# A change to a kernel

A Trainium2 kernel in Tile for eight cores. Each change is traced through the code before it is run; then its result is given, and at the end why.

## The inputs

From the reference program:

~~~python
kernel_name = 'mk_perceiver_d1_seqx_r4_9c0083'
~~~

The reference program's inputs, by name, type and shape, before any split over the cores:

~~~text
x: bfloat16 [2, 256, 256]
ctx_1024: bfloat16 [2, 4096, 256]
L0_xattn_w_q: bfloat16 [256, 1024]
L0_xattn_w_k: bfloat16 [256, 1024]
L0_xattn_w_v: bfloat16 [256, 1024]
L0_xattn_w_o: bfloat16 [1024, 256]
L0_attn_Wq: bfloat16 [256, 1024]
L0_attn_Wkv: bfloat16 [256, 2048]
L0_attn_Wo: bfloat16 [1024, 256]
L0_attn_pre_proj: bfloat16 [16, 16]
L0_attn_post_proj: bfloat16 [16, 16]
L0_attn_mem_k: bfloat16 [16, 16, 64]
L0_attn_mem_v: bfloat16 [16, 16, 64]
L0_ffn_w_gate: bfloat16 [768, 256]
L0_ffn_w_up: bfloat16 [768, 256]
L0_ffn_w_down: bfloat16 [256, 768]
~~~

## The kernel

This version passes the check below.

~~~python
from concourse import bass, mybir
from concourse.libnrt import (
    PhysicalAddress,
    get_dma_mask_from_physical,
    logical_to_physical_core_id,
)
BF = mybir.dt.bfloat16
F32 = mybir.dt.float32
I16 = mybir.dt.int16
U16 = mybir.dt.uint16
ALU = mybir.AluOpType
ACTF = mybir.ActivationFunctionType
AX = mybir.AxisListType
POOL = mybir.EngineType.Pool
ALL8 = [list(range(8))]
QMAX = 32767.0
SAFE = 60.0
def input_shard_spec():
    grp = ("core_b", "hbm")
    all8 = ("core_a", "core_b", "hbm")
    return {
        "x": ("core_a", None, None),
        "ctx_1024": ("core_a", "hbm", None),
        "L0_xattn_w_q": (None, grp),
        "L0_xattn_w_k": (None, grp),
        "L0_xattn_w_v": (None, grp),
        "L0_ffn_w_gate": (all8, None),
        "L0_ffn_w_up": (all8, None),
        "L0_ffn_w_down": (all8, None),
    }
def _peers(arm):
    me = arm.logical % 8
    base = arm.logical - me
    out = []
    for r in range(8):
        phys = logical_to_physical_core_id(base + r, arm.node_id_4, trn_type="TRN2")
        out.append((r, phys, PhysicalAddress.from_phys(phys)))
    return me, int(arm) % 128, out
def _engine_sets(src, peers, wanted):
    legal = {r: get_dma_mask_from_physical(src, phys) for r, phys, _ in peers if r in wanted}
    far = [r for r in wanted if legal[r] != 0xFFFF]
    near = [r for r in wanted if legal[r] == 0xFFFF]
    masks, taken = {}, 0
    if far:
        per = max(1, 8 // max(len(far), 1)) if near else 8 // len(far)
        pool = [e for e in range(16) if legal[far[0]] >> e & 1]
        for k, r in enumerate(far):
            m = sum(1 << e for e in pool[k * per : (k + 1) * per])
            masks[r] = m
            taken |= m
    if near:
        pool = [e for e in range(16) if not taken >> e & 1]
        per = len(pool) // len(near)
        for k, r in enumerate(near):
            masks[r] = sum(1 << e for e in pool[k * per : (k + 1) * per])
    return masks
def _transfer(mask, src, dst, pa, sem):
    return bass.RemoteDMATransfer(
        dma_engine_mask=mask,
        srcs=[src],
        dsts=[bass.Dst(dst, rid=pa.rid, pnc=pa.pnc, write_sem=sem)],
    )
def kernel(tc, ins, outs):
    nc = tc.nc
    out = outs[0]
    x = ins["x"]
    ctx = ins["ctx_1024"]
    V, S, T, G, SP = nc.vector, nc.scalar, nc.tensor, nc.gpsimd, nc.sync
    r_v = V.partition_id() % 4
    r_sp = SP.partition_id() % 4
    with tc.sbuf_pool(name="main", bufs=1) as mp:
        ctxn = mp.tile([128, 16, 256], BF, name="ctxn")
        cv = ctx[0].rearrange("(p c) d -> p c d", c=16)
        xt = mp.tile([128, 2, 256], BF, name="xt")
        wq = mp.tile([128, 2, 256], BF, name="wq")
        wk = mp.tile([128, 2, 256], BF, name="wk")
        wv = mp.tile([128, 2, 256], BF, name="wv")
        SP.dma_start(out=xt[:], in_=x[0].rearrange("(c p) d -> p c d", p=128))
        S.dma_start(out=ctxn[:, 0:4, :], in_=cv[:, 0:4, :])
        SP.dma_start(out=wk[:], in_=ins["L0_xattn_w_k"][:, :].rearrange("(c p) n -> p c n", p=128))
        S.dma_start(out=ctxn[:, 4:8, :], in_=cv[:, 4:8, :])
        SP.dma_start(out=wq[:], in_=ins["L0_xattn_w_q"][:, :].rearrange("(c p) n -> p c n", p=128))
        SP.dma_start(out=ctxn[:, 8:12, :], in_=cv[:, 8:12, :])
        SP.dma_start(out=ctxn[:, 12:16, :], in_=cv[:, 12:16, :])
        SP.dma_start(out=wv[:], in_=ins["L0_xattn_w_v"][:, :].rearrange("(c p) n -> p c n", p=128))
        wgu = mp.tile([96, 2, 256], BF, name="wgu")
        SP.dma_start(out=wgu[:, 0, :], in_=ins["L0_ffn_w_gate"][:, :])
        SP.dma_start(out=wgu[:, 1, :], in_=ins["L0_ffn_w_up"][:, :])
        wdn = mp.tile([32, 768], BF, name="wdn")
        SP.dma_start(out=wdn[:], in_=ins["L0_ffn_w_down"][:, :])
        idb = mp.tile([128, 128], BF, name="idb")
        G.memset(idb[:], 0.0)
        G.affine_select(out=idb[:], in_=idb[:], compare_op=ALU.not_equal, fill=1.0, base=0,
                        pattern=[[-1, 128]], channel_multiplier=1)
        mhalf = mp.tile([128, 2], F32, name="mhalf")
        G.memset(mhalf[:], -0.5)
        pid4 = mp.tile([128, 4], F32, name="pid4")
        pid1 = mp.tile([128, 1], F32, name="pid1")
        G.memset(pid4[:], 0.0)
        V.tensor_copy(pid1[:], pid4[:, bass.ds(r_v, 1)])
        warm = mp.tile([128, 2], F32, name="warm")
        S.activation(warm[:], mhalf[:], ACTF.Exp)
        VA = mp.tile([128, 32, 4, 65], BF, name="VA")
        ctxT = mp.tile([128, 4, 2, 512], BF, name="ctxT")
        ctxR = [mp.tile([128, 2, 2, 512], BF, name=f"ctxR{h}") for h in range(2)]
        def layernorm(src, dst, tag):
            p, n = src[0].shape[0], len(src)
            st = mp.tile([p, n, 6], F32, name=f"st{tag}")
            mv = mp.tile([p, n, 2], F32, name=f"mv{tag}")
            ve = mp.tile([p, n], F32, name=f"ve{tag}")
            rs = mp.tile([p, n], F32, name=f"rs{tag}")
            for k in range(n):
                V.bn_stats(out=st[:, k, :], in_=src[k])
                V.bn_aggr(out=mv[:, k, :], in_=st[:, k, :])
            V.tensor_scalar(ve[:], mv[:, :, 1], 1e-5, None, ALU.add)
            G.tensor_tensor(rs[:], ve[:], mhalf[0:p, 0:n], ALU.pow)
            def apply(k):
                V.tensor_scalar(dst[k], src[k], mv[:, k, 0:1], rs[:, k : k + 1], ALU.subtract, ALU.mult)
            return apply
        KT = mp.tile([128, 2, 4096], BF, name="KT")
        qT = mp.tile([128, 2, 256], BF, name="qT")
        xn = mp.tile([128, 2, 256], BF, name="xn")
        xnT = mp.tile([128, 2, 256], BF, name="xnT")
        on = mp.tile([128, 2, 4, 64], BF, name="on")
        oT = [mp.tile([128, 2, 128], BF, name=f"oT{t}") for t in range(2)]
        wTg = mp.tile([128, 4, 96], BF, name="wTg")
        wTd = mp.tile([128, 6, 32], BF, name="wTd")
        oT_all = [mp.tile([128, 4, 2, 128], BF, name=f"oT_all{t}") for t in range(2)]
        wt_all_gu = mp.tile([128, 4, 8, 96], BF, name="wt_all_gu")
        wt_all_d = mp.tile([128, 8, 6, 32], BF, name="wt_all_d")
        mx_all = mp.tile([4, 8], F32, name="mx_all")
        mh_all = mp.tile([1, 8], F32, name="mh_all")
        yall = mp.tile([64, 8, 256], BF, name="yall")
        sg = mp.tile([96, 2, 8], F32, name="sg")
        rg = mp.tile([96, 2, 8], F32, name="rg")
        tg = mp.tile([96, 2, 8, 32], F32, name="tg")
        qg = mp.tile([96, 2, 8, 32], I16, name="qg")
        dg = mp.tile([96, 2, 8, 32], BF, name="dg")
        sd = mp.tile([32, 24], F32, name="sd")
        rd = mp.tile([32, 24], F32, name="rd")
        td = mp.tile([32, 24, 32], F32, name="td")
        qd = mp.tile([32, 24, 32], I16, name="qd")
        dd = mp.tile([32, 24, 32], BF, name="dd")
        wgv = wgu[:].rearrange("p t (b e) -> p t b e", e=32)
        wdv0 = wdn[:].rearrange("p (b e) -> p b e", e=32)
        sgb, rgb = (t[:].unsqueeze(3).broadcast_to([96, 2, 8, 32]) for t in (sg, rg))
        sdb, rdb = (t[:].unsqueeze(2).broadcast_to([32, 24, 32]) for t in (sd, rd))
        deq = [
            lambda: V.tensor_reduce(sg[:], wgv, AX.X, ALU.max, apply_absolute_value=True),
            lambda: V.tensor_reduce(sd[:], wdv0, AX.X, ALU.max, apply_absolute_value=True),
            lambda: (V.tensor_scalar(sg[:], sg[:], 1.0 / 7.0, 1e-12, ALU.mult, ALU.max),
                     V.tensor_scalar(sd[:], sd[:], 1.0 / 7.0, 1e-12, ALU.mult, ALU.max),
                     V.reciprocal(rg[:], sg[:]), V.reciprocal(rd[:], sd[:])),
            lambda: G.tensor_tensor(tg[:], wgv, rgb, ALU.mult),
            lambda: G.tensor_tensor(td[:], wdv0, rdb, ALU.mult),
            lambda: V.tensor_scalar(qg[:], tg[:], 7.0, -8.0, ALU.min, ALU.max),
            lambda: V.tensor_scalar(qd[:], td[:], 7.0, -8.0, ALU.min, ALU.max),
            lambda: V.tensor_tensor(dg[:], qg[:], sgb, ALU.mult),
            lambda: V.tensor_tensor(dd[:], qd[:], sdb, ALU.mult),
        ]
        wo = mp.tile([128, 8, 256], BF, name="wo")
        aWq = mp.tile([128, 2, 1024], BF, name="aWq")
        aWkv = mp.tile([128, 2, 2048], BF, name="aWkv")
        aWo = mp.tile([128, 8, 256], BF, name="aWo")
        preE = mp.tile([128, 16], BF, name="preE")
        postE = mp.tile([128, 16], BF, name="postE")
        memk = mp.tile([16, 16, 64], BF, name="memk")
        memv = mp.tile([128, 16, 64], BF, name="memv")
        xown = mp.tile([64, 256], BF, name="xown")
        idf = mp.tile([128, 128], F32, name="idf")
        KT2 = mp.tile([128, 8, 272], BF, name="KT2")
        V2 = mp.tile([96, 3, 1024], BF, name="V2")
        xT2 = mp.tile([128, 2, 272], BF, name="xT2")
        Qbd = mp.tile([128, 8, 8, 4, 8], BF, name="Qbd")
        Pm = mp.tile([128, 8, 288], BF, name="Pm")
        m8 = mp.tile([128, 8], F32, name="m8")
        BDpre = mp.tile([128, 16, 8], BF, name="BDpre")
        BDpost = mp.tile([128, 16, 8], BF, name="BDpost")
        m8s = mp.tile([128, 8], F32, name="m8s")
        i4 = mp.tile([128, 8], F32, name="i4")
        c4 = mp.tile([128, 8], F32, name="c4")
        q4 = mp.tile([128, 1], F32, name="q4")
        tpos = mp.tile([128, 35], F32, name="tpos")
        cm = mp.tile([128, 35], BF, name="cm")
        cmask = mp.tile([128, 32], BF, name="cmask")
        gate = []
        late = mybir.DependencyInfo(mybir.DependencyClass.Sync, mybir.DependencyReason.DATA)
        def late_pool():
            G.memset(memv[:], 0.0)
            G.tensor_copy(idf[:], idb[:])
            G.memset(yall[:], 0.0)
            G.memset(xT2[:, :, 0:16], 0.0)
            G.memset(Qbd[:], 0.0)
            G.memset(Pm[:], 0.0)
            G.iota(i4[:], pattern=[[4, 8]], base=0, channel_multiplier=0, allow_small_or_imprecise_dtypes=True)
            G.iota(tpos[:], pattern=[[1, 35]], base=-3, channel_multiplier=0, allow_small_or_imprecise_dtypes=True)
        def late_dma(**kw):
            tc.add_manual_dep(SP.dma_start(**kw).ins, gate[3].ins.name, late, reason="behind the ctx exchange")
        def late_loads():
            late_dma(out=wo[:], in_=ins["L0_xattn_w_o"][:, :].rearrange("(c p) n -> p c n", p=128))
            late_dma(out=aWq[:], in_=ins["L0_attn_Wq"][:, :].rearrange("(c p) n -> p c n", p=128))
            late_dma(out=aWkv[:], in_=ins["L0_attn_Wkv"][:, :].rearrange("(c p) n -> p c n", p=128))
            late_dma(out=aWo[:], in_=ins["L0_attn_Wo"][:, :].rearrange("(c p) n -> p c n", p=128))
            pre, post = ins["L0_attn_pre_proj"], ins["L0_attn_post_proj"]
            for src, dst in ((pre, preE), (post, postE)):
                late_dma(out=dst[:], in_=src[:, :].unsqueeze(1).broadcast_to([16, 8, 16]))
            late_dma(out=memk[:], in_=ins["L0_attn_mem_k"][:, :, :].rearrange("h m d -> m h d"))
            late_dma(out=memv[0:16, :, :], in_=ins["L0_attn_mem_v"][:, :, :].rearrange("h m d -> m h d"))
            late_dma(
                out=xown[:],
                in_=x[0].rearrange("(i r) d -> r i d", r=4)[bass.ds(r_sp, 1), :, :].rearrange("o i d -> (o i) d"),
            )
        def late_constants():
            V.tensor_reduce(m8[:], idf[:].rearrange("p (h i) -> p i h", i=8), AX.X, ALU.add)
            V.tensor_scalar(m8s[:], m8[:], 0.125, None, ALU.mult)
            m8sb = m8s[:].unsqueeze(1).broadcast_to([128, 16, 8])
            m8b = m8[:].unsqueeze(1).broadcast_to([128, 16, 8])
            G.tensor_tensor(BDpre[:], preE[:].unsqueeze(2).broadcast_to([128, 16, 8]), m8sb, ALU.mult)
            G.tensor_tensor(BDpost[:], postE[:].unsqueeze(2).broadcast_to([128, 16, 8]), m8b, ALU.mult)
            V.tensor_tensor(c4[:], i4[:], m8[:], ALU.mult)
            V.tensor_reduce(q4[:], c4[:], AX.X, ALU.add)
        def late_constants2(bank):
            V.tensor_scalar(cm[:], tpos[:], q4[:], -1e30, ALU.is_gt, ALU.mult)
            V.tensor_copy(cmask[:], cm[:, bass.ds(3 - r_v, 32)])
            mk = bank.tile([128, 8, 16], BF, name="pj", tag="pj")
            for c in range(8):
                T.transpose(mk[:, c, :], memk[:, 2 * c : 2 * c + 2, :], idb[0:16, 0:16])
            V.tensor_copy(KT2[:, :, 0:16], mk[:])
        with (
            tc.psum_pool(name="ps_sc", bufs=2) as psc,
            tc.psum_pool(name="ps_acc", bufs=1) as pacc,
            tc.psum_pool(name="ps_pj", bufs=2) as ppj,
            tc.sbuf_pool(name="ptp", bufs=4) as ptp,
        ):
            kmx = mp.tile([128, 24], F32, name="kmx")
            kjunk = mp.tile([128, 2, 512], BF, name="kjunk")
            kbd = mp.tile([128, 2], BF, name="kbd")
            qabs = mp.tile([128, 2, 256], BF, name="qabs")
            okc = mp.tile([128, 1], F32, name="okc")
            okj = mp.tile([128, 8], F32, name="okj")
            one1 = mp.tile([128, 1], F32, name="one1")
            flag = mp.tile([1, 1], mybir.dt.int32, name="flag")
            def bound_keys():
                G.memset(kbd[:], 0.0)
                for hf in range(2):
                    sl = slice(64 * hf, 64 * hf + 64)
                    V.tensor_reduce(kbd[sl, hf : hf + 1], kmx[sl, :], AX.X, ALU.max, apply_absolute_value=True)
            def bound_check():
                bd = ppj.tile([128, 8], F32, name="pj", tag="pj")
                for q in range(2):
                    for pr in range(2):
                        o = 4 * q + 2 * pr
                        T.matmul(bd[:, o : o + 2], lhsT=qabs[:, pr, 128 * q : 128 * q + 128], rhs=kbd[:],
                                 start=True, stop=True, skip_group_check=True)
                V.tensor_scalar(okj[:], bd[:], 8.0 * SAFE, None, ALU.is_le, ALU.add, accum_out=okc[:])
            def bound_flag():
                tot = ppj.tile([1, 1], F32, name="pj", tag="pj")
                T.matmul(tot[:], lhsT=okc[:], rhs=one1[:], start=True, stop=True)
                V.tensor_scalar(flag[:], tot[:], 1023.5, None, ALU.is_lt)
            def exact_softmax():
                ks = mp.tile([128, 4096], BF, name="ks")
                vs = mp.tile([128, 32, 65], BF, name="vs")
                qs = mp.tile([128, 128], BF, name="qs")
                ax = mp.tile([128, 8, 65], F32, name="ax")
                mj = mp.tile([128, 4], F32, name="mj")
                nm = mp.tile([128, 1], F32, name="nm")
                hm = mp.tile([128, 2], F32, name="hm")
                G.memset(hm[:], 0.0)
                for hf in range(2):
                    G.memset(hm[64 * hf : 64 * hf + 64, hf : hf + 1], 1.0)
                def score_block(j):
                    sc = psc.tile([128, 1024], F32, name="sc", tag="sc")
                    for b in range(2):
                        T.matmul(sc[:, 512 * b : 512 * b + 512], lhsT=qs[:],
                                 rhs=ks[:, 1024 * j + 512 * b : 1024 * j + 512 * b + 512],
                                 start=True, stop=True, skip_group_check=True)
                    return sc
                with tc.For_i(0, 8) as i:
                    pr, pq = i // 4, i // 2
                    hf = i % 2
                    V.tensor_scalar(qs[:], qT[:].rearrange("p a (q n) -> p (a q) n", q=2)[:, bass.ds(pq, 1), :]
                                    .rearrange("p o n -> p (o n)"), hm[:, bass.ds(hf, 1)], None, ALU.mult)
                    V.tensor_copy(ks[:], KT[:, bass.ds(pr, 1), :].rearrange("p o n -> p (o n)"))
                    V.tensor_copy(vs[:], VA[:, :, bass.ds(pr * 2 + hf, 1), :].rearrange("p c o e -> p c (o e)"))
                    pa = ppj.tile([128, 65], F32, name="pj", tag="pj")
                    for j in range(4):
                        V.tensor_reduce(mj[:, j : j + 1], score_block(j)[:], AX.X, ALU.max)
                    V.tensor_reduce(nm[:], mj[:], AX.X, ALU.max)
                    V.tensor_scalar(nm[:], nm[:], -0.125, None, ALU.mult)
                    for j in range(4):
                        sc = score_block(j)
                        pe = ptp.tile([128, 1024], BF, name="pt", tag="pt")
                        S.activation(pe[:], sc[:], ACTF.Exp, bias=nm[:], scale=0.125)
                        tp = ppj.tile([128, 1024], BF, name="pj", tag="pj")
                        for c in range(8):
                            T.transpose(tp[:, 128 * c : 128 * c + 128], pe[:, 128 * c : 128 * c + 128], idb[:])
                        pt = ptp.tile([128, 1024], BF, name="pt", tag="pt")
                        V.tensor_copy(pt[:], tp[:])
                        for c in range(8):
                            T.matmul(pa[:], lhsT=pt[:, 128 * c : 128 * c + 128], rhs=vs[:, 8 * j + c, :],
                                     start=(j == 0 and c == 0), stop=(j == 3 and c == 7))
                    V.tensor_copy(ax[:, bass.ds(i, 1), :].rearrange("p o n -> p (o n)"), pa[:])
                for q in range(2):
                    for pr in range(2):
                        V.tensor_copy(acc[q][:, 2 * pr : 2 * pr + 2, :], ax[:, 4 * pr + 2 * q : 4 * pr + 2 * q + 2, :])
            def unit_src(u):
                h, o = u // 2, u % 2
                t = ctxT[:, h, :, :] if h < 4 else ctxR[(h - 4) // 2][:, h % 2, :, :]
                return lambda k, a, n: t[:, k, 256 * o + a : 256 * o + a + n]
            def k_proj(u):
                src = unit_src(u)
                kp = ppj.tile([128, 2, 256], F32, name="pj", tag="pj")
                for pr in range(2):
                    for k in range(2):
                        T.matmul(kp[:, pr, :], lhsT=wk[:, k, 128 * pr : 128 * pr + 128], rhs=src(k, 0, 256),
                                 start=k == 0, stop=k == 1)
                gate.append(V.tensor_scalar(KT[:, :, 256 * u : 256 * u + 256], kp[:], 1.0, None, ALU.mult, ALU.max,
                                            accum_out=kmx[:, u : u + 1]))
            def key_min(u):
                if u % 2:
                    V.tensor_scalar(kjunk[:], KT[:, :, 256 * u - 256 : 256 * u + 256], 1.0, None, ALU.mult, ALU.min,
                                    accum_out=kmx[:, 16 + u // 2 : 17 + u // 2])
            def v_proj(u, evac):
                src = unit_src(u)
                vp = ppj.tile([128, 2, 4, 64], F32, name="pj", tag="pj")
                for c in range(2):
                    for k in range(2):
                        T.matmul(vp[:, c, :, :], lhsT=src(k, 128 * c, 128), rhs=wv[:, k, :], start=k == 0, stop=k == 1)
                evac(VA[:, 2 * u : 2 * u + 2, :, 0:64], vp[:])
            acc = [pacc.tile([128, 4, 65], F32, name=f"acc{q}") for q in range(2)]
            pts = {}
            def scores(ch):
                sc = psc.tile([128, 2, 2, 256], F32, name="sc", tag="sc")
                for pr in range(2):
                    for hf in range(2):
                        T.matmul(sc[:, hf, pr, :],
                                 lhsT=KT[64 * hf : 64 * hf + 64, pr, 128 * ch : 128 * ch + 128],
                                 rhs=qT[64 * hf : 64 * hf + 64, pr, :], start=True, stop=True,
                                 skip_group_check=True)
                pt = ptp.tile([128, 2, 2, 256], BF, name="pt", tag="pt")
                S.activation(pt[:], sc[:], ACTF.Exp, scale=0.125)
                pts[ch] = pt
            def pv(ch, qs=(0, 1)):
                pt = pts[ch]
                for q in qs:
                    for pr in range(2):
                        for hf in range(2):
                            h = 2 * pr + hf
                            T.matmul(acc[q][:, h, :], lhsT=pt[:, hf, pr, 128 * q : 128 * q + 128], rhs=VA[:, ch, h, :],
                                     start=(ch == 0 and h == 0), stop=(ch == 31), skip_group_check=True)
            def ctx_transpose(h, tp):
                for c in range(4):
                    for k in range(2):
                        T.transpose(tp[:, k, 128 * c : 128 * c + 128],
                                    ctxn[:, 4 * h + c, 128 * k : 128 * k + 128], idb[:])
            sched = {mybir.EngineType.PE, mybir.EngineType.DVE, mybir.EngineType.Activation}
            with tc.manual_schedule(engines=sched):
                xn_apply = layernorm([xt[:, k, :] for k in range(2)], [xn[:, k, :] for k in range(2)], "x")
                tq = psc.tile([128, 2, 2, 512], BF, name="sc", tag="sc")
                ctx_transpose(0, tq[:, 0, :, :])
                S.copy(ctxT[:, 0, :, :], tq[:, 0, :, :])
                xn_apply(0)
                xn_apply(1)
                tp = ppj.tile([128, 2, 256], BF, name="pj", tag="pj")
                for t in range(2):
                    for k in range(2):
                        T.transpose(tp[:, k, 128 * t : 128 * t + 128], xn[:, t, 128 * k : 128 * k + 128], idb[:])
                V.tensor_copy(xnT[:], tp[:])
                k_proj(0)
                qp = ppj.tile([128, 2, 256], F32, name="pj", tag="pj")
                for pr in range(2):
                    for k in range(2):
                        T.matmul(qp[:, pr, :], lhsT=wq[:, k, 128 * pr : 128 * pr + 128], rhs=xnT[:, k, :],
                                 start=k == 0, stop=k == 1)
                S.copy(qT[:], qp[:])
                ctx_transpose(1, tq[:, 1, :, :])
                V.tensor_copy(ctxT[:, 1, :, :], tq[:, 1, :, :])
                k_proj(1)
            def keep_warm(dst, n):
                for _ in range(n):
                    T.matmul(dst, lhsT=idb[:, 0 : dst.shape[0]], rhs=KT[:, 0, 0:512], start=True, stop=True,
                             skip_group_check=True)
            def unit(u):
                scores(2 * u)
                if u >= 14:
                    pv(2 * u - 2)
                scores(2 * u + 1)
                if u == 15:
                    bound_flag()
                if u < 2:
                    tp = ppj.tile([128, 2, 512], BF, name="pj", tag="pj")
                    ctx_transpose(2 + u, tp[:])
                    V.tensor_copy(ctxT[:, 2 + u, :, :], tp[:])
                if u + 2 < 16:
                    k_proj(u + 2)
                if 0 < u < 14:
                    pv(2 * u - 2)
                v_proj(u, S.copy if u < 10 and u % 2 else V.tensor_copy)
                if u > 0:
                    pv(2 * u - 1)
                if u == 2:
                    late_loads()
                    S.activation(qabs[:], qT[:], ACTF.Abs)
                if u > 1 and deq:
                    deq.pop(0)()
                if u == 2:
                    key_min(1)
                if u > 0 and u + 2 < 16:
                    key_min(u + 2)
            G.memset(VA[:, :, :, 64:65], 1.0)
            with tc.manual_schedule(engines=sched):
                unit(0)
                unit(1)
            with tc.collective(replica_groups=ALL8, shared_outs=[ctxR[0][:], ctxR[1][:]], sems=2, stream="c") as cc:
                for arm in tc.SwitchCoreId([POOL], n=256):
                    me, src, peers = _peers(arm)
                    _, phys, pa = peers[me ^ 1]
                    mask = get_dma_mask_from_physical(src, phys)
                    for h in range(2):
                        cc.remote_dma_fused([
                            _transfer(mask, ctxT[:, 2 * h : 2 * h + 2, :, :], ctxR[h][:], pa, cc.sems[h].sem)])
                for h in range(2):
                    cc.wait_inc(cc.sems[h], 16, acquire=[ctxR[h][:]])
            G.memset(one1[:], 1.0)
            late_pool()
            with tc.manual_schedule(engines=sched):
                for u in range(2, 16):
                    unit(u)
                    if u == 11:
                        tp = ppj.tile([128, 576], BF, name="pj", tag="pj")
                        for t in range(2):
                            for k in range(2):
                                T.transpose(tp[:, 96 * (2 * t + k) : 96 * (2 * t + k) + 96],
                                            dg[:, t, 4 * k : 4 * k + 4, :], idb[0:96, 0:96])
                        for k in range(6):
                            T.transpose(tp[:, 384 + 32 * k : 384 + 32 * k + 32], dd[:, 4 * k : 4 * k + 4, :],
                                        idb[0:32, 0:32])
                        V.tensor_copy(wTg[:], tp[:, 0:384].rearrange("p (t e) -> p t e", e=96))
                        V.tensor_copy(wTd[:], tp[:, 384:576].rearrange("p (t e) -> p t e", e=32))
                    if u == 9:
                        late_constants()
                    if u == 10:
                        late_constants2(ppj)
                    if u == 13:
                        bound_keys()
                    if u == 14:
                        bound_check()
                for q in range(2):
                    pv(30, (q,))
                    pv(31, (q,))
            unsafe = nc.values_load(flag[0:1, 0:1], min_val=0, max_val=1)
            with tc.If(unsafe > 0):
                exact_softmax()
            with tc.manual_schedule(engines=sched):
                rden = mp.tile([128, 2, 4], F32, name="rden")
                for q in range(2):
                    V.reciprocal(rden[:, q, :], acc[q][:, :, 64])
                    V.tensor_tensor(on[:, q, :, :], acc[q][:, :, 0:64],
                                    rden[:, q, :].unsqueeze(2).broadcast_to([128, 4, 64]), ALU.mult)
                dm = psc.tile([128, 1024], F32, name="sc", tag="sc")
                keep_warm(dm[:, 0:512], 1)
                for q in range(2):
                    tp = ppj.tile([128, 2, 128], BF, name="pj", tag="pj")
                    for pr in range(2):
                        T.transpose(tp[:, pr, :], on[:, q, 2 * pr : 2 * pr + 2, :], idb[:])
                    (V.tensor_copy if q else S.copy)(oT[q][:], tp[:])
        with tc.collective(replica_groups=ALL8, shared_outs=[wt_all_gu[:], wt_all_d[:]], sems=1, stream="w") as cc:
            (rw,) = cc.sems
            inc = 0
            for arm in tc.SwitchCoreId([POOL], n=256):
                me, src, peers = _peers(arm)
                masks = _engine_sets(src, peers, range(8))
                for t in range(4):
                    cc.remote_dma_fused([
                        _transfer(masks[r], wTg[:, t, :], wt_all_gu[:, t, me, :], pa, rw.sem) for r, _, pa in peers])
                cc.remote_dma_fused([
                    _transfer(masks[r], wTd[:], wt_all_d[:, me, :, :], pa, rw.sem) for r, _, pa in peers])
            cc.wait_inc(rw, 5 * 16, acquire=[wt_all_gu[:], wt_all_d[:]])
        with tc.collective(replica_groups=ALL8, shared_outs=[oT_all[0][:], oT_all[1][:]], sems=2, stream="o") as cc:
            for arm in tc.SwitchCoreId([POOL], n=256):
                me, src, peers = _peers(arm)
                mine = [r for r in range(8) if r // 4 == me // 4]
                masks = _engine_sets(src, peers, mine)
                for t in range(2):
                    cc.remote_dma_fused([
                        _transfer(masks[r], oT[t][:], oT_all[t][:, me % 4, :, :], pa, cc.sems[t].sem)
                        for r, _, pa in peers if r in mine])
            for t in range(2):
                cc.wait_inc(cc.sems[t], 16, acquire=[oT_all[t][:]])
        with tc.psum_pool(name="ps_x2", bufs=1) as px2, tc.psum_pool(name="ps2", bufs=7) as p2:
            def bank(shape, dt=F32):
                return p2.tile(shape, dt, name="bk", tag="bk")
            oTo = mp.tile([128, 8, 64], BF, name="oTo")
            xTo = mp.tile([128, 2, 64], BF, name="xTo")
            x1n = mp.tile([128, 2, 256], BF, name="x1n")
            negm = mp.tile([128, 8], F32, name="negm")
            ssum = mp.tile([128, 8], F32, name="ssum")
            rsum = mp.tile([128, 8], F32, name="rsum")
            BDg = mp.tile([128, 8, 128], BF, name="BDg")
            AT = mp.tile([96, 3, 8, 128], BF, name="AT")
            oT2 = [mp.tile([128, 4, 64], BF, name=f"oT2{i}") for i in range(2)]
            x2p = px2.tile([64, 256], F32, name="x2p")
            def k_half(t, i, evac):
                kp = bank([128, 4, 128])
                for c4 in range(4):
                    for k in range(2):
                        c = 4 * i + c4
                        T.matmul(kp[:, c4, :], lhsT=aWkv[:, k, 128 * c : 128 * c + 128],
                                 rhs=xT2[:, k, 16 + 128 * t : 144 + 128 * t], start=k == 0, stop=k == 1)
                evac(KT2[:, 4 * i : 4 * i + 4, 16 + 128 * t : 144 + 128 * t], kp[:])
            def v_block(jc, n):
                m = (96, 96, 80)[jc]
                vp = bank([96, 512])
                if jc == 0:
                    T.matmul(vp[0:m, :], lhsT=idb[:, 0:96], rhs=memv[:, 8 * n : 8 * n + 8, :], start=True, stop=False)
                for k in range(2):
                    T.matmul(vp[0:m, :], lhsT=xT2[:, k, 96 * jc : 96 * jc + m],
                             rhs=aWkv[:, k, 1024 + 512 * n : 1024 + 512 * n + 512],
                             start=(k == 0 and jc > 0), stop=k == 1)
                return lambda evac: evac(V2[0:m, jc, 512 * n : 512 * n + 512], vp[0:m, :])
            def dots(groups):
                dp = bank([128, sum(48 + 32 * g for g in groups)])
                spans, o = [], 0
                for g in groups:
                    n = 48 + 32 * g
                    for c2 in range(2):
                        for hq in range(4):
                            c = 2 * hq + c2
                            T.matmul(dp[32 * hq : 32 * hq + 32, o : o + n], lhsT=Qbd[:, c, g, :, :],
                                     rhs=KT2[:, c, 0:n], start=c2 == 0, stop=c2 == 1, skip_group_check=True)
                    spans.append((g, o, n))
                    o += n
                ds_ = mp.tile([128, o], BF, name=f"ds{groups[0]}")
                return spans, dp, ds_
            xps = {}
            def mix(spans, ds_):
                xp = bank(ds_.shape)
                T.matmul(xp[:], lhsT=BDpre[:], rhs=ds_[:], start=True, stop=False, skip_group_check=True)
                for g, o, n in spans:
                    T.matmul(xp[:, o + n - 32 : o + n], lhsT=idb[:], rhs=cmask[:], start=False,
                             stop=True, skip_group_check=True)
                    xps[g] = xp[:, o : o + n]
            def rowmax(g):
                V.tensor_reduce(negm[:, g : g + 1], xps[g], AX.X, ALU.max, negate=True)
            def expo(g):
                S.activation(Pm[:, g, 0 : 48 + 32 * g], xps[g], ACTF.Exp, bias=negm[:, g : g + 1],
                             accum_out=ssum[:, g : g + 1])
            def rden2(g, eng):
                V.reciprocal(rsum[:, g : g + 2], ssum[:, g : g + 2])
                for k in (g + 1, g):
                    eng.tensor_scalar(BDg[:, k, :], BDpost[:].rearrange("p k i -> p (k i)"), rsum[:, k : k + 1], None,
                                      ALU.mult)
            def attn_t(j0, j1, g0, g1, evac):
                ap = bank([96, j1 - j0, g1 - g0, 128])
                for jc in range(j0, j1):
                    for g in range(g0, g1):
                        T.matmul(ap[:, jc - j0, g - g0, :], lhsT=Pm[:, g, 96 * jc : 96 * jc + 96],
                                 rhs=BDg[:, g, :], start=True, stop=True, skip_group_check=True)
                evac(AT[:, j0:j1, g0:g1, :], ap[:])
            hf32 = mp.tile([64, 1, 256], F32, name="hf32")
            wdv = wt_all_d[:].rearrange("p r c e -> p c r e")
            x2s = mp.tile([64, 256], F32, name="x2s")
            def gate_up(hT, t):
                pp = bank([128, 384])
                for c in range(6):
                    for k in range(2):
                        w = wt_all_gu[:, 2 * t + k, :, :].rearrange("p r e -> p (r e)")
                        T.matmul(pp[:, 64 * c : 64 * c + 64], lhsT=w[:, 128 * c : 128 * c + 128],
                                 rhs=hT[:, 64 * k : 64 * k + 64], start=k == 0, stop=k == 1)
                return pp
            st1 = mp.tile([128, 1], F32, name="st1")
            st4 = mp.tile([128, 4], F32, name="st4")
            hT0 = mp.tile([128, 128], BF, name="hT0")
            sg0 = mp.tile([128, 384], F32, name="sg0")
            ag = mp.tile([128, 384], F32, name="ag")
            au = mp.tile([128, 384], F32, name="au")
            sl0 = mp.tile([128, 384], F32, name="sl0")
            pr0 = mp.tile([128, 384], F32, name="pr0")
            m1 = mp.tile([1, 1], F32, name="m1")
            m4 = mp.tile([4, 1], F32, name="m4")
            gh = mp.tile([1, 1], F32, name="gh")
            gm = mp.tile([4, 1], F32, name="gm")
            sv = mp.tile([128, 5], F32, name="sv")
            iv = mp.tile([128, 5], F32, name="iv")
            s_h, s_u, s_g, s_2, s_o = (sv[:, k : k + 1] for k in range(5))
            i_h, i_u, i_g, i_2, i_o = (iv[:, k : k + 1] for k in range(5))
            hi = mp.tile([128, 128], I16, name="hi")
            hT1 = mp.tile([128, 128], BF, name="hT1")
            k4 = mp.tile([128, 2], F32, name="k4")
            gi = mp.tile([128, 384], I16, name="gi")
            sg1 = mp.tile([128, 384], F32, name="sg1")
            su = mp.tile([128, 384], U16, name="su")
            ui = mp.tile([128, 384], I16, name="ui")
            g2 = mp.tile([128, 384], I16, name="g2")
            oi = mp.tile([128, 384], I16, name="oi")
            ob = mp.tile([128, 384], BF, name="ob")
            hs = [slice(0, 192), slice(192, 384)]
            def share_max(src, dst, stream):
                with tc.collective(replica_groups=ALL8, shared_outs=[dst[:]], sems=1, stream=stream) as cc:
                    (rm,) = cc.sems
                    for arm in tc.SwitchCoreId([POOL], n=256):
                        me, src_, peers = _peers(arm)
                        masks = _engine_sets(src_, peers, range(8))
                        one = {r: m & -m for r, m in masks.items()}
                        cc.remote_dma_fused([
                            _transfer(one[r], src[:], dst[:, me : me + 1], pa, rm.sem) for r, _, pa in peers])
                    cc.wait_inc(rm, 8, acquire=[dst[:]])
            with tc.manual_schedule(engines=sched):
                x1p = [bank([128, 256]) for _ in range(2)]
                dm = bank([128, 512])
                for t in range(2):
                    T.matmul(x1p[t][:], lhsT=idb[:], rhs=xt[:, t, :], start=True, stop=False)
                T.matmul(x2p[:], lhsT=idb[0:64, 0:64], rhs=xown[:], start=True, stop=False)
                keep_warm(dm[:], 5)
                for t in range(2):
                    V.tensor_copy(oTo[:, :, 32 * t : 32 * t + 32],
                                  oT_all[t][:].rearrange("p a b (i r) -> p (a b) i r", r=4)
                                  [:, :, :, bass.ds(r_v, 1)].rearrange("p c i o -> p c (i o)"))
                apply = []
                for t in range(2):
                    for c in range(8):
                        T.matmul(x1p[t][:], lhsT=oT_all[t][:, c // 2, c % 2, :], rhs=wo[:, c, :], start=False,
                                 stop=c == 7)
                    apply.append(layernorm([x1p[t][:]], [x1n[:, t, :]], f"x1{t}"))
                apply[0](0)
                apply[1](0)
                for c in range(8):
                    T.matmul(x2p[:], lhsT=oTo[:, c, :], rhs=wo[:, c, :], start=False, stop=False)
                def x1_transpose(t):
                    tp = bank([128, 2, 128], BF)
                    for k in range(2):
                        T.transpose(tp[:, k, :], x1n[:, t, 128 * k : 128 * k + 128], idb[:])
                    S.copy(xT2[:, :, 16 + 128 * t : 144 + 128 * t], tp[:])
                def own_rows(t):
                    V.tensor_copy(xTo[:, :, 32 * t : 32 * t + 32],
                                  xT2[:, :, 16 + 128 * t : 144 + 128 * t].rearrange("p k (i r) -> p k i r", r=4)
                                  [:, :, :, bass.ds(r_v, 1)].rearrange("p k i o -> p k (i o)"))
                def queries(par):
                    qp = bank([128, 4, 8, 8])
                    for c in range(par, 8, 2):
                        for k in range(2):
                            T.matmul(qp[:, c // 2, :, :], lhsT=aWq[:, k, 128 * c : 128 * c + 128], rhs=xTo[:, k, :],
                                     start=k == 0, stop=k == 1)
                    for hf in range(2):
                        sl = slice(64 * hf, 64 * hf + 64)
                        (S.copy if par else V.tensor_copy)(Qbd[sl, par::2, :, 2 * par + hf, :], qp[sl, :, :, :])
                x1_transpose(0)
                own_rows(0)
                x1_transpose(1)
                own_rows(1)
                k_half(0, 0, V.tensor_copy)
                queries(0)
                queries(1)
                k_half(0, 1, S.copy)
                k_half(1, 0, V.tensor_copy)
                k_half(1, 1, S.copy)
                v_block(0, 0)(S.copy)
                d7 = dots((7,))
                V.tensor_copy(d7[2][:], d7[1][:])
                d6 = dots((6,))
                S.copy(d6[2][:], d6[1][:])
                d5 = dots((5, 4))
                mix(d7[0], d7[2])
                rowmax(7)
                S.copy(d5[2][:], d5[1][:])
                mix(d6[0], d6[2])
                expo(7)
                rowmax(6)
                d3 = dots((3, 2, 1, 0))
                V.tensor_copy(d3[2][:], d3[1][:])
                expo(6)
                mix(d5[0], d5[2])
                rowmax(5)
                rowmax(4)
                expo(5)
                expo(4)
                mix(d3[0], d3[2])
                for g in (3, 2, 1, 0):
                    rowmax(g)
                for g in (3, 2, 1, 0):
                    expo(g)
                v01 = v_block(0, 1)
                rden2(6, V)
                attn_t(0, 2, 6, 8, S.copy)
                rden2(4, V)
                v10 = v_block(1, 0)
                v01(V.tensor_copy)
                attn_t(2, 3, 5, 8, S.copy)
                rden2(2, V)
                attn_t(0, 2, 4, 6, S.copy)
                rden2(0, V)
                v10(V.tensor_copy)
                v20 = v_block(2, 0)
                attn_t(0, 2, 2, 4, S.copy)
                v20(V.tensor_copy)
                attn_t(0, 1, 0, 2, S.copy)
                v_block(1, 1)(V.tensor_copy)
                v_block(2, 1)(S.copy)
                for i in range(2):
                    op = bank([128, 4, 8, 8])
                    for c in range(4 * i, 4 * i + 4):
                        for jc in range(3):
                            kk = (96, 96, 80)[jc]
                            g0 = (0, 2, 5)[jc]
                            for hf in range(2):
                                h = 2 * c + hf
                                T.matmul(op[64 * hf : 64 * hf + 64, c % 4, g0:8, :],
                                         lhsT=V2[0:kk, jc, 64 * h : 64 * h + 64],
                                         rhs=AT[0:kk, jc, g0:8, 8 * h : 8 * h + 8], start=jc == 0, stop=jc == 2,
                                         skip_group_check=True)
                    (V.tensor_copy if i else S.copy)(oT2[i][:], op[:].rearrange("p c g i -> p c (g i)"))
                for c in range(8):
                    T.matmul(x2p[:], lhsT=oT2[c // 4][:, c % 4, :], rhs=aWo[:, c, :], start=False, stop=c == 7)
                S.activation(warm[:], oT2[0][:, 0, 0:2], ACTF.Sigmoid)
                layernorm([x2p[:]], [hf32[:, 0, :]], "x2")(0)
                hTp = bank([128, 128])
                keep_warm(bank([64, 512])[:], 5)
                for k in range(2):
                    T.transpose(hTp[:, 64 * k : 64 * k + 64], hf32[:, 0, 128 * k : 128 * k + 128], idf[0:64, 0:64])
                V.tensor_copy(hT0[:], hTp[:])
                V.tensor_reduce(st1[:], hTp[:], AX.X, ALU.max, apply_absolute_value=True)
                u0p = gate_up(hT0, 1)
                mp1 = bank([1, 128])
                T.transpose(mp1[:], st1[:], idf[:])
                V.tensor_reduce(m1[:], mp1[:], AX.X, ALU.max)
                g0p = gate_up(hT0, 0)
                V.tensor_reduce(st4[:, 0:1], u0p[:], AX.X, ALU.max, apply_absolute_value=True)
                S.activation(ag[:], g0p[:], ACTF.Abs)
                S.activation(sg0[:], g0p[:], ACTF.Sigmoid)
                S.activation(au[:], u0p[:], ACTF.Abs)
            share_max(m1, mh_all, "h")
            with tc.manual_schedule(engines=sched):
                V.tensor_reduce(st4[:, 1:2], ag[:], AX.X, ALU.max)
                V.tensor_reduce(gh[:], mh_all[:], AX.X, ALU.max)
                V.tensor_tensor_reduce(out=sl0[:], in0=sg0[:], in1=ag[:], scale=1.0, scalar=0.0, op0=ALU.mult,
                                       op1=ALU.max, accum_out=st4[:, 2:3])
                keep_warm(bank([128, 512])[:], 3)
                hp = bank([128, 1])
                T.matmul(hp[:], lhsT=gh[:].broadcast_to([1, 128]), rhs=one1[0:1, :], start=True, stop=True)
                V.tensor_scalar(s_h, hp[:], 1.0 / QMAX, 1e-12, ALU.mult, ALU.max)
                V.reciprocal(i_h, s_h)
                V.tensor_tensor_reduce(out=pr0[:], in0=sl0[:], in1=au[:], scale=1.0, scalar=0.0, op0=ALU.mult,
                                       op1=ALU.max, accum_out=st4[:, 3:4])
                S.activation(hi[:], hTp[:], ACTF.Copy, scale=i_h)
                S.activation(hT1[:], hi[:], ACTF.Copy, scale=s_h)
                keep_warm(bank([128, 512])[:], 3)
                mp4 = bank([4, 128])
                T.transpose(mp4[:], st4[:], idf[:])
                V.tensor_reduce(m4[:], mp4[:], AX.X, ALU.max)
                g1p = gate_up(hT1, 0)
                u1p = gate_up(hT1, 1)
                S.copy(x2s[:], x2p[:])
            share_max(m4, mx_all, "m")
            with tc.manual_schedule(engines=sched):
                V.tensor_reduce(gm[:], mx_all[:], AX.X, ALU.max)
                bp = bank([128, 4])
                T.matmul(bp[:], lhsT=gm[:].broadcast_to([4, 128]), rhs=idf[0:4, 0:4], start=True, stop=True)
                V.tensor_scalar(sv[:, 1:5], bp[:], 1.0 / QMAX, 1e-12, ALU.mult, ALU.max)
                V.reciprocal(iv[:, 1:5], sv[:, 1:5])
                for a in hs:
                    V.tensor_scalar(gi[:, a], g1p[:, a], i_g, None, ALU.mult)
                    S.activation(sg1[:, a], gi[:, a], ACTF.Sigmoid, scale=s_g)
                V.tensor_scalar(k4[:, 0:1], s_g, i_2, 1.0 / 65536.0, ALU.mult, ALU.mult)
                V.tensor_scalar(k4[:, 1:2], s_2, s_u, i_o, ALU.mult, ALU.mult)
                S.activation(ui[:], u1p[:], ACTF.Copy, scale=i_u)
                fp = bank([64, 8, 32])
                for a in hs:
                    V.tensor_scalar(su[:, a], sg1[:, a], 65536.0, None, ALU.mult)
                for a in hs:
                    V.scalar_tensor_tensor(g2[:, a], gi[:, a], k4[:, 0:1], su[:, a], ALU.mult, ALU.mult)
                for k, a in enumerate(hs):
                    V.scalar_tensor_tensor(oi[:, a], g2[:, a], k4[:, 1:2], ui[:, a], ALU.mult, ALU.mult)
                    S.copy(ob[:, a], oi[:, a])
                    if k == 0:
                        keep_warm(bank([128, 512])[:], 6)
                    for c in range(3 * k, 3 * k + 3):
                        T.matmul(fp[:], lhsT=ob[:, 64 * c : 64 * c + 64], rhs=wdv[:, c, :, :], start=c == 0,
                                 stop=c == 5)
            ysb = mp.tile([64, 256], BF, name="ysb")
            V.scalar_tensor_tensor(ysb[:], fp[:].rearrange("p r e -> p (r e)"), s_o[0:64, :], x2s[:], ALU.mult, ALU.add)
            with tc.collective(replica_groups=ALL8, shared_outs=[yall[:]], sems=1, stream="y") as cc:
                (ry,) = cc.sems
                for arm in tc.SwitchCoreId([POOL], n=256):
                    me, src, peers = _peers(arm)
                    _, phys0, pa0 = peers[0]
                    mask = get_dma_mask_from_physical(src, phys0)
                    cc.remote_dma_fused([_transfer(mask, ysb[:], yall[:, me, :], pa0, ry.sem)])
                    if me == 0:
                        cc.wait_inc(ry, 4 * 16 + 4 * 8, acquire=[yall[:]])
            SP.dma_start(out=out[:, :, :].rearrange("b (i r) d -> i b r d", r=4),
                         in_=yall[:].rearrange("i (b r) d -> i b r d", b=2))
~~~

## The check

Each version is built for the chip and then run in the instruction-level simulator with its race detector on. The run must end, and the outputs must be finite and agree with the reference within bounds. A version can fail by a data race, a semaphore race, a deadlock, NaN or inf, wrong values, a read of memory that it has not written, or a refusal by the build. The simulator fills memory that was never written with NaN and refuses most reads of bytes that still belong to an earlier tile. Tile gives a tile its slot at its first write; tiles of one tag take their slots in the order in which the code first writes them, while other ready work may be reordered; a deadlock over slots is found when the kernel is built.

## Change 1, to the kernel above

~~~diff
--- before.py
+++ after.py
@@ -195,7 +195,7 @@
             G.iota(i4[:], pattern=[[4, 8]], base=0, channel_multiplier=0, allow_small_or_imprecise_dtypes=True)
             G.iota(tpos[:], pattern=[[1, 35]], base=-3, channel_multiplier=0, allow_small_or_imprecise_dtypes=True)
         def late_dma(**kw):
-            tc.add_manual_dep(SP.dma_start(**kw).ins, gate[3].ins.name, late, reason="behind the ctx exchange")
+            tc.add_manual_dep(SP.dma_start(**kw).ins, gate[2].ins.name, late, reason="behind the ctx exchange")
         def late_loads():
             late_dma(out=wo[:], in_=ins["L0_xattn_w_o"][:, :].rearrange("(c p) n -> p c n", p=128))
             late_dma(out=aWq[:], in_=ins["L0_attn_Wq"][:, :].rearrange("(c p) n -> p c n", p=128))
@@ -306,7 +306,7 @@
             def unit_src(u):
                 h, o = u // 2, u % 2
                 t = ctxT[:, h, :, :] if h < 4 else ctxR[(h - 4) // 2][:, h % 2, :, :]
-                return lambda k, a, n: t[:, k, 256 * o + a : 256 * o + a + n]
+                return lambda k, a, n, r=slice(0, 128): t[r, k, 256 * o + a : 256 * o + a + n]
             def k_proj(u):
                 src = unit_src(u)
                 kp = ppj.tile([128, 2, 256], F32, name="pj", tag="pj")
@@ -348,6 +348,48 @@
                             h = 2 * pr + hf
                             T.matmul(acc[q][:, h, :], lhsT=pt[:, hf, pr, 128 * q : 128 * q + 128], rhs=VA[:, ch, h, :],
                                      start=(ch == 0 and h == 0), stop=(ch == 31), skip_group_check=True)
+            lo, hi_ = slice(0, 64), slice(64, 128)
+            def score_half(sc, ch, hf, pr):
+                sl = (lo, hi_)[hf]
+                T.matmul(sc[:, hf, pr, :], lhsT=KT[sl, pr, 128 * ch : 128 * ch + 128], rhs=qT[sl, pr, :],
+                         start=True, stop=True, skip_group_check=True)
+            def pv_half(ch, q, h, r):
+                first = ch == 0 and h == 0 and r == hi_
+                T.matmul(acc[q][:, h, :], lhsT=pts[ch][r, h % 2, h // 2, 128 * q : 128 * q + 128], rhs=VA[r, ch, h, :],
+                         start=first, stop=ch == 31, skip_group_check=True)
+            def scores_v(u, i, vp):
+                ch, src = 2 * u + i, unit_src(u)
+                sc = psc.tile([128, 2, 2, 256], F32, name="sc", tag="sc")
+                def v(k, r):
+                    T.matmul(vp[:, i, :, :], lhsT=src(k, 128 * i, 128, r), rhs=wv[r, k, :],
+                             start=(r == hi_ and k == 0), stop=(r == lo and k == 1), skip_group_check=True)
+                for n in range(2):
+                    score_half(sc, ch, 0, n)
+                    v(n, hi_)
+                for n in range(2):
+                    v(n, lo)
+                    score_half(sc, ch, 1, n)
+                pt = ptp.tile([128, 2, 2, 256], BF, name="pt", tag="pt")
+                S.activation(pt[:], sc[:], ACTF.Exp, scale=0.125)
+                pts[ch] = pt
+            def k_pv(u):
+                src = unit_src(u + 2)
+                kp = ppj.tile([128, 2, 256], F32, name="pj", tag="pj")
+                for pr in range(2):
+                    ch = 2 * u - 2 + pr
+                    for ra, rb in ((lo, hi_), (hi_, lo)):
+                        for k in range(2):
+                            T.matmul(kp[:, pr, :], lhsT=wk[ra, k, 128 * pr : 128 * pr + 128], rhs=src(k, 0, 256, ra),
+                                     start=(ra == lo and k == 0), stop=(ra == hi_ and k == 1), skip_group_check=True)
+                            for h in range(4):
+                                pv_half(ch, k, h, rb)
+                V.tensor_scalar(KT[:, :, 256 * u + 512 : 256 * u + 768], kp[:], 1.0, None, ALU.mult, ALU.max,
+                                accum_out=kmx[:, u + 2 : u + 3])
+            def pv_pair(ch):
+                for ra, rb in ((hi_, lo), (lo, hi_)):
+                    for h in range(4):
+                        pv_half(ch, 0, h, ra)
+                        pv_half(ch, 1, h, rb)
             def ctx_transpose(h, tp):
                 for c in range(4):
                     for k in range(2):
@@ -381,23 +423,24 @@
                     T.matmul(dst, lhsT=idb[:, 0 : dst.shape[0]], rhs=KT[:, 0, 0:512], start=True, stop=True,
                              skip_group_check=True)
             def unit(u):
-                scores(2 * u)
+                vp = ppj.tile([128, 2, 4, 64], F32, name="pj", tag="pj")
+                scores_v(u, 0, vp)
                 if u >= 14:
-                    pv(2 * u - 2)
-                scores(2 * u + 1)
+                    pv_pair(2 * u - 2)
+                scores_v(u, 1, vp)
+                (S.copy if u < 10 and u % 2 else V.tensor_copy)(VA[:, 2 * u : 2 * u + 2, :, 0:64], vp[:])
                 if u == 15:
                     bound_flag()
                 if u < 2:
                     tp = ppj.tile([128, 2, 512], BF, name="pj", tag="pj")
                     ctx_transpose(2 + u, tp[:])
                     V.tensor_copy(ctxT[:, 2 + u, :, :], tp[:])
-                if u + 2 < 16:
-                    k_proj(u + 2)
-                if 0 < u < 14:
-                    pv(2 * u - 2)
-                v_proj(u, S.copy if u < 10 and u % 2 else V.tensor_copy)
-                if u > 0:
-                    pv(2 * u - 1)
+                if u == 0:
+                    k_proj(2)
+                elif u + 2 < 16:
+                    k_pv(u)
+                else:
+                    pv_pair(2 * u - 1)
                 if u == 2:
                     late_loads()
                     S.activation(qabs[:], qT[:], ACTF.Abs)
@@ -611,7 +654,7 @@
                 for t in range(2):
                     T.matmul(x1p[t][:], lhsT=idb[:], rhs=xt[:, t, :], start=True, stop=False)
                 T.matmul(x2p[:], lhsT=idb[0:64, 0:64], rhs=xown[:], start=True, stop=False)
-                keep_warm(dm[:], 5)
+                keep_warm(dm[:], 4)
                 for t in range(2):
                     V.tensor_copy(oTo[:, :, 32 * t : 32 * t + 32],
                                   oT_all[t][:].rearrange("p a b (i r) -> p (a b) i r", r=4)
~~~

### Trace

1. Hunks in order.
 - `late_dma`: the manual dependency moves from `gate[3]` to `gate[2]`.
 - `unit_src`: the returned lambda gains a partition slice `r`.
 - New helpers: `score_half`, `pv_half`, `scores_v`, `k_pv` and `pv_pair`. They split contractions into rows 0-63 and 64-127. They touch tags `sc`, `pj` and `pt`, plus `acc[q]`, `KT`, `kmx` and `pts`.
 - `unit`: `vp` comes from tag `pj` at the head, the V projection is woven into the scores, and the K projection is woven into PV.
 - `keep_warm(dm[:], 5)` becomes 4.

2. Is `gate[2]` present when `late_loads()` runs? `k_proj(0)` and `k_proj(1)` append in the first block, and `unit(0)` calls `k_proj(2)`. That makes three entries before `unit(2)` runs `late_loads()`. `k_pv` appends nothing, so index 3 would be out of range while index 2 is valid. The target is a VectorE write of KT in unit 0, earlier than any late DMA, and it waits on no late load. No cycle arises. The `memv` memset and its later DMA are ordered by tile tracking as two writes of one tile.

3. Does every K unit get produced? `k_proj` covers 0, 1 and 2. `k_pv(u)` runs for u=1..13 and writes `KT[:, :, 256 * u + 512 : 256 * u + 768]`, which is unit u+2 = 3..15, with `kmx` column u+2. The columns stay 0..15, and `key_min(u + 2)` follows in the same unit. `scores_v(u)` reads unit u, written two units earlier. This closes.

4. Are the sources written? `k_pv(1)` reads unit 3, which is `ctxT` block 1, written in the opening block. `k_pv(2)` reads unit 4, block 2, transposed in `unit(0)`. `k_pv(6)` reads unit 8, in `ctxR[0]`, after `wait_inc` with `acquire`. The V projection in unit 0 reads block 0. All have writers.

5. Are PV chunks covered once? `k_pv(u)` takes `ch = 2 * u - 2 + pr`: u=1 gives 0 and 1, u=7 gives 12 and 13, u=13 gives 24 and 25. Unit 14 gives 26 and 27, unit 15 gives 28 and 29, and the tail `pv` gives 30 and 31. Within a chunk, k selects q, h runs 0..3, and `rb` takes both halves. `pts[2u-1]` and its VA rows come from unit u-1. Coverage is complete.

6. Start flags in `acc[q]`: the tile takes 4*65*4 = 1040 bytes, one bank. For ch=0 the order is `(lo, hi_)` first, so `rb` is high. `first = ch == 0 and h == 0 and r == hi_` fires at the first matmul of each q. Heads 1..3 find clear bits and overwrite, and the low half adds. Arithmetic closes if issue order is also write order.

7. Start flags in `vp` and `kp`: for `vp`, high k=0 starts, high k=1 adds, low k=0 adds, and low k=1 stops. The start for i=1 clears bits of i=0 columns that are already finished, keeping their data. `kp` behaves alike from low to high. The values close under the same condition.

8. Slots of `pj` (two): unit 0 writes vp, then tp, then kp. The copy out of `vp` precedes the third first write. Later units use vp then kp. Unit 15 uses vp then tot, with `vp` evacuated before `bound_flag()`. PE never waits on an evacuation whose inputs come later. PSUM remains 4 + 2 + 2 = 8 banks. No deadlock appears.

9. Operand legality: lhsT and rhs of each half matmul share start partition 0 or 64 with K=64. For example, `pts[ch][r, ...]` is [64,128] and `VA[r, ch, h, :]` is [64,65]. Outputs span 128 partitions. These are legal row tiles.

10. Do two row tiles meet in one bank? `sc` is 4096 bytes, two banks selected by hf, and `vp` is 2*4*64*4 = 2048 bytes, one bank. The issue order in `scores_v` is: score low to sc bank 0, `v(0, hi_)` to vp, score low to sc bank 0, `v(1, hi_)` to vp, `v(0, lo)` to vp, score high to sc bank 1, `v(1, lo)` to vp, score high. Inside each pairing the banks differ. At the seam, `v(n, hi_)` with n=1 is directly followed by `v(n, lo)` with n=0. They use row groups 64-127 and 0-63, the same bank, all quadrants, and the same 256 columns.

11. What orders that seam? Both are TensorE instructions in one `manual_schedule`, with no wait between them. The low rows become free when the second low score ends, and that score was issued just before `v(1, hi_)`. So `v(0, lo)` can stream while the high matmul is still writing its last columns. The Trainium skill's PSUM page states that different row tiles may not access one bank at the same time and that software must synchronise them. It reports `PSUM_COLLISION` at 4 or more fp32 columns per matmul. Tile supplies only queue order between two TensorE instructions, which is not enough across row tiles. The earlier `v_proj` used all 128 rows, so it had no such pair.

12. Other places. In `k_pv`, `kp` low is followed by four high PV matmuls of 65 columns (260 against 256), then `kp` high. The separation rests on timing, with no wait. `acc[q]` gets high then low in the same way. In `pv_pair` the seam goes low to `acc[1]`, then low to `acc[0]`. The old `scores` sent its two halves to different banks. These places are weaker than the seam in step 11, which occurs twice in every unit from unit 0.

13. The `keep_warm` count only changes throwaway matmuls into `dm`. This closes.

14. Weighing: indices, coverage, flags, slots and shapes all hold. The remaining fault is the adjacent `v(1, hi_)` and `v(0, lo)` writes into the `vp` bank from different row tiles with nothing but queue order. It is met first in unit 0, before the similar `kp` and `acc` cases. Whether the checker treats TensorE row tiles as concurrent is not printed, so a pass stays possible. The forecast is a PSUM bank conflict.

Verdict before the run: it fails with a data race (chance of passing: 42 in 100).

### Result

The version failed with a data race.

~~~text
concourse.bass_interp.WorkerRaceCondition: Worker process crashed during simulation: 1 (exit code 1), 2 (exit code 1), 3 (exit code 1), 4 (exit code 1), 5 (exit code 1), 6 (exit code 1), 7 (exit code 1), 8 (exit code 1)
Worker 1 raised bass_rust.PsumBankConflict: PSUM bank conflict (core 0): PE WRITE(pj_270) and the earlier PE WRITE(pj_270) both use PSUM bank 6, partitions 0-31, and nothing orders them: the earlier instruction is PE instruction #72 and engine PE is only synchronized with PE instructions through #40. PSUM collision: two Tensor Engine matmuls from different row tiles (stationary operands at SBUF partitions 64 and 0, tiling mode 64x128) write the same PSUM bank quadrant (partitions 0-127 and 0-127) without ordering. The PE array runs different row tiles of one tiling mode concurrently; on trn2 t [cut]
Prior Instruction I-275 :  PE Matmult out=[dt.float32@pj_270_set:[[512, 128], [1, 256]]] in=[dt.bfloat16@wv_105_set+33024:[[512, 64], [1, 256]], dt.bfloat16@ctxT_133_set+262656:[[4096, 64], [1, 128]]] start_tensor_calc=False stop_tensor_calc=False tile_size=(64, 128) tile_position=(64, 0) ldweights=False  layer=timed_kernel
Current Instruction I-276 :  PE Matmult out=[dt.float32@pj_270_set:[[512, 128], [1, 256]]] in=[dt.bfloat16@wv_105_set:[[512, 64], [1, 256]], dt.bfloat16@ctxT_133_set:[[4096, 64], [1, 128]]] start_tensor_calc=False stop_tensor_calc=False tile_size=(64, 128) tile_position=(0, 0) ldweights=False  layer=timed_kernel
Prior Instruction Traceback:
File "kernel.py", line 455, in kernel
unit(0)
File "kernel.py", line 427, in unit
scores_v(u, 0, vp)
File "kernel.py", line 368, in scores_v
v(n, hi_)
File "kernel.py", line 364, in v
T.matmul(vp[:, i, :, :], lhsT=src(k, 128 * i, 128, r),
~~~

## Why change 1 failed

Another version passed the same check. Against the failing version (the hunks that bear on the fault; 2 others are left out):

~~~diff
--- before.py
+++ after.py
@@ -348,48 +348,6 @@
                             h = 2 * pr + hf
                             T.matmul(acc[q][:, h, :], lhsT=pt[:, hf, pr, 128 * q : 128 * q + 128], rhs=VA[:, ch, h, :],
                                      start=(ch == 0 and h == 0), stop=(ch == 31), skip_group_check=True)
-            lo, hi_ = slice(0, 64), slice(64, 128)
-            def score_half(sc, ch, hf, pr):
-                sl = (lo, hi_)[hf]
-                T.matmul(sc[:, hf, pr, :], lhsT=KT[sl, pr, 128 * ch : 128 * ch + 128], rhs=qT[sl, pr, :],
-                         start=True, stop=True, skip_group_check=True)
-            def pv_half(ch, q, h, r):
-                first = ch == 0 and h == 0 and r == hi_
-                T.matmul(acc[q][:, h, :], lhsT=pts[ch][r, h % 2, h // 2, 128 * q : 128 * q + 128], rhs=VA[r, ch, h, :],
-                         start=first, stop=ch == 31, skip_group_check=True)
-            def scores_v(u, i, vp):
-                ch, src = 2 * u + i, unit_src(u)
-                sc = psc.tile([128, 2, 2, 256], F32, name="sc", tag="sc")
-                def v(k, r):
-                    T.matmul(vp[:, i, :, :], lhsT=src(k, 128 * i, 128, r), rhs=wv[r, k, :],
-                             start=(r == hi_ and k == 0), stop=(r == lo and k == 1), skip_group_check=True)
-                for n in range(2):
-                    score_half(sc, ch, 0, n)
-                    v(n, hi_)
-                for n in range(2):
-                    v(n, lo)
-                    score_half(sc, ch, 1, n)
-                pt = ptp.tile([128, 2, 2, 256], BF, name="pt", tag="pt")
-                S.activation(pt[:], sc[:], ACTF.Exp, scale=0.125)
-                pts[ch] = pt
-            def k_pv(u):
-                src = unit_src(u + 2)
-                kp = ppj.tile([128, 2, 256], F32, name="pj", tag="pj")
-                for pr in range(2):
-                    ch = 2 * u - 2 + pr
-                    for ra, rb in ((lo, hi_), (hi_, lo)):
-                        for k in range(2):
-                            T.matmul(kp[:, pr, :], lhsT=wk[ra, k, 128 * pr : 128 * pr + 128], rhs=src(k, 0, 256, ra),
-                                     start=(ra == lo and k == 0), stop=(ra == hi_ and k == 1), skip_group_check=True)
-                            for h in range(4):
-                                pv_half(ch, k, h, rb)
-                V.tensor_scalar(KT[:, :, 256 * u + 512 : 256 * u + 768], kp[:], 1.0, None, ALU.mult, ALU.max,
-                                accum_out=kmx[:, u + 2 : u + 3])
-            def pv_pair(ch):
-                for ra, rb in ((hi_, lo), (lo, hi_)):
-                    for h in range(4):
-                        pv_half(ch, 0, h, ra)
-                        pv_half(ch, 1, h, rb)
             def ctx_transpose(h, tp):
                 for c in range(4):
                     for k in range(2):
@@ -423,24 +381,23 @@
                     T.matmul(dst, lhsT=idb[:, 0 : dst.shape[0]], rhs=KT[:, 0, 0:512], start=True, stop=True,
                              skip_group_check=True)
             def unit(u):
-                vp = ppj.tile([128, 2, 4, 64], F32, name="pj", tag="pj")
-                scores_v(u, 0, vp)
+                scores(2 * u)
                 if u >= 14:
-                    pv_pair(2 * u - 2)
-                scores_v(u, 1, vp)
-                (S.copy if u < 10 and u % 2 else V.tensor_copy)(VA[:, 2 * u : 2 * u + 2, :, 0:64], vp[:])
+                    pv(2 * u - 2)
+                scores(2 * u + 1)
                 if u == 15:
                     bound_flag()
                 if u < 2:
                     tp = ppj.tile([128, 2, 512], BF, name="pj", tag="pj")
                     ctx_transpose(2 + u, tp[:])
                     V.tensor_copy(ctxT[:, 2 + u, :, :], tp[:])
-                if u == 0:
-                    k_proj(2)
-                elif u + 2 < 16:
-                    k_pv(u)
-                else:
-                    pv_pair(2 * u - 1)
+                if u + 2 < 16:
+                    k_proj(u + 2)
+                if 0 < u < 14:
+                    pv(2 * u - 2)
+                v_proj(u, S.copy if u < 10 and u % 2 else V.tensor_copy)
+                if u > 0:
+                    pv(2 * u - 1)
                 if u == 2:
                     late_loads()
                     S.activation(qabs[:], qT[:], ACTF.Abs)
~~~

In `scores_v`, the first loop ends with `v(1, hi_)` and the second begins with `v(0, lo)`. Both write `vp[:, i, :, :]`, a `pj` tile in one 2 KiB bank: the same 256 columns, all 128 partitions. The first takes its operands from partitions 64-127, the second from 0-63, so they are two row tiles of the 64x128 mode. Nothing orders them at that seam. The message names exactly this pair in `unit(0)`: I-275 at `tile_position=(64, 0)` and I-276 at `(0, 0)`, both writing `pj_270`, bank 6.

The deciding rule is in the message and on the Trainium skill's PSUM page: different row tiles must not write one bank at once, and software must keep them apart. Tile gives two TensorE instructions queue order only.

The repair restores `v_proj` and `k_proj` with full 128-row contractions and `pv` likewise, and drops the half-row helpers. The K, V and PV accumulations then each use all 128 rows, so none of them switches row tile within a bank, which cures the fault.

A chip would likely be harmed too: the PSUM page reports error 1004 for such writes at 4 or more columns, and these have 256. This kernel on a chip: not run.

The trace in hindsight. Steps 10 and 11 decided it: they name `v(1, hi_)` followed by `v(0, lo)` in the `vp` bank, the pair in the message. Step 8 is false in one detail: it says that later units use `vp` then `kp`, but unit 1 also takes a `tp`, because the branch is `if u < 2`, and unit 14 takes only `vp`. Its finding of no slot deadlock stands, since unit 1 repeats the order of unit 0 and the version was built and reached the simulator. The result settles the doubt left in step 14, whether the checker treats row tiles as concurrent: it does. The closing of step 7, which rests on the condition of step 6, "if issue order is also write order", is therefore not enough for `vp`: nothing keeps the two writes apart in time. The seams of step 12 in `kp` and `acc[q]` were not reached, so the message does not judge them; the passing version has none of them, since `k_proj` and `pv` use all 128 rows. Its `scores` still uses two row tiles, but each hf half has its own 2 KiB bank.

To carry over. When a contraction is split into row halves that accumulate into one PSUM tile, check every switch of row half for something other than TensorE queue order between the two writes to that bank.
